# A change to a kernel

A Trainium2 kernel in Tile. Each change is traced through the code before it is run; then its result is given, and at the end why.

## The inputs

The reference program's inputs, by name, type and shape:

~~~text
x: float32 [16, 128, 256]
ctx_512: float32 [16, 128, 128]
itok_BxS2xS_0_7: int32 [16, 128, 128]
L0_attn_Wq: float32 [256, 256]
L0_attn_bq: float32 [256]
L0_attn_Wk: float32 [256, 256]
L0_attn_bk: float32 [256]
L0_attn_Wv: float32 [256, 256]
L0_attn_bv: float32 [256]
L0_attn_Wo: float32 [256, 256]
L0_attn_bo: float32 [256]
L0_xattn_proj_in: float32 [8, 512, 256]
L0_xattn_proj_out: float32 [8, 256, 512]
L0_ffn_weight: float32 [256, 256]
~~~

## The kernel

This version passes the check below.

~~~python
from contextlib import ExitStack
import concourse.bass as bass
import concourse.tile as tile
from concourse import mybir
from concourse.bass import ts
from concourse.masks import make_identity
from concourse._compat import with_exitstack
F32 = mybir.dt.float32
BF16 = mybir.dt.bfloat16
I32 = mybir.dt.int32
AF = mybir.ActivationFunctionType
ALU = mybir.AluOpType
AX = mybir.AxisListType
P = 128
MASKED = -1e30
TAKEN = -3e38
MAGIC = 12582912.0
def view(ap, offset, dims):
    return bass.AP(ap.tensor, ap.offset + offset, [ap.ap[0], *dims])
@with_exitstack
def decoder_kernel(ctx: ExitStack, tc: tile.TileContext, i: dict, out: bass.AP):
    nc = tc.nc
    NB, S, D = 16, 128, 256
    NH, DH, TOPK = 16, 16, 32
    E, DFF = 8, 512
    SIZES = (1, 1, 2, 2, 2, 2, 2, 2, 2)
    FIRST = [sum(SIZES[:t]) for t in range(len(SIZES))]
    NT = len(SIZES)
    TB = max(SIZES)
    T = TB * S
    DC = D // P
    FC = DFF // P
    HC = NH // DC
    NQ = S // 16
    SCALE = 1.0 / (DH ** 0.5)
    const = ctx.enter_context(tc.tile_pool(name="const", bufs=1))
    wts = ctx.enter_context(tc.tile_pool(name="wts", bufs=1))
    b1 = ctx.enter_context(tc.tile_pool(name="b1", bufs=1))
    b2 = ctx.enter_context(tc.tile_pool(name="b2", bufs=2))
    b3 = ctx.enter_context(tc.tile_pool(name="b3", bufs=3))
    PS = bass.MemoryType.PSUM
    ps = ctx.enter_context(tc.tile_pool(name="ps", bufs=4, space=PS))
    psh = ctx.enter_context(tc.tile_pool(name="psh", bufs=2, space=PS))
    pso = ctx.enter_context(tc.tile_pool(name="pso", bufs=2, space=PS))
    def psum(name, dtype=F32):
        return ps.tile([P, 512], dtype, tag="ps", name=name)
    def load(t, q):
        n, toks = SIZES[t], slice(FIRST[t] * S, (FIRST[t] + SIZES[t]) * S)
        xT = b2.tile([P, DC, T], F32, tag="xT", name=f"xT{t}")
        q.dma_start(xT[:, :, : n * S], i["xT"][:, toks].rearrange("(c p) s -> p c s", p=P))
        x = b3.tile([P, TB, D], F32, tag="x", name=f"x{t}")
        nc.sync.dma_start(x[:, :n], i["x"][toks, :].rearrange("(b p) d -> p b d", p=P))
        return xT, x
    def load_gates(t):
        n, bs = SIZES[t], slice(FIRST[t], FIRST[t] + SIZES[t])
        w = b3.tile([P, TB, S], F32, tag="ctx", name=f"ctx{t}")
        nc.sync.dma_start(w[:, :n], i["ctx_512"][bs].rearrange("b k s -> k b s"))
        k = b3.tile([P, TB, S], I32, tag="tok", name=f"tok{t}")
        nc.sync.dma_start(k[:, :n], i["itok"][bs].rearrange("b k s -> k b s"))
        return w, k
    def weight(name, loads):
        w = wts.tile([P, DC, D], F32, tag=name, name=name)
        src = i[name].rearrange("(c p) o -> p c o", p=P)
        for q, cols in loads:
            q.dma_start(w[:, :, cols], src[:, :, cols])
        return w
    bq = const.tile([P, DC], F32, name="bq")
    bk = const.tile([P, DC], F32, name="bk")
    nc.scalar.dma_start(bq, i["bq"])
    nc.scalar.dma_start(bk, i["bk"])
    wqT = weight("WqT", [(nc.sync, ts(0, P))])
    wkT = weight("WkT", [(nc.scalar, ts(0, P))])
    tc.keep_in_program_order(nc.scalar.preload_act_table_set("natural_log_exp_and_others"))
    loaded = load(0, nc.sync)
    for w, name in ((wqT, "WqT"), (wkT, "WkT")):
        nc.sync.dma_start(w[:, :, ts(1, P)], i[name].rearrange("(c p) o -> p c o", p=P)[:, :, ts(1, P)])
    wvT = weight("WvT", [(nc.sync, slice(0, D))])
    bv = const.tile([P, D], F32, name="bv")
    bo = const.tile([P, D], F32, name="bo")
    nc.scalar.dma_start(bv, i["bv"].partition_broadcast(P))
    nc.scalar.dma_start(bo, i["bo"].partition_broadcast(P))
    next_loaded = load(1, nc.sync)
    woT = weight("WoT", [(nc.sync, slice(0, D))])
    gates0 = load_gates(0)
    hada = wts.tile([P, P], F32, name="hada")
    wf = wts.tile([P, DC, D], F32, tag="Wf", name="Wf")
    w_in = wts.tile([P, E, DC, DFF], F32, name="w_in")
    w_out = wts.tile([P, E, FC, D], F32, name="w_out")
    def load_experts(es):
        for e in es:
            nc.sync.dma_start(w_in[:, e], i["w_in"][e].rearrange("(c p) d -> p c d", p=P))
            nc.sync.dma_start(w_out[:, e], i["w_out"][e].rearrange("(c p) d -> p c d", p=P))
    load_experts(range(0, 3))
    hmask = const.tile([P, HC], F32, name="hmask")
    nc.gpsimd.memset(hmask, 1.0)
    for base, step in ((0, 1), (DH - 1, -1)):
        nc.gpsimd.affine_select(
            out=hmask, in_=hmask, compare_op=ALU.is_ge, fill=0.0, base=base, pattern=[[-DH * step, HC]],
            channel_multiplier=step,
        )
    cm8 = const.tile([P, HC, 16], F32, name="cm8")
    nc.gpsimd.memset(cm8, 0.0)
    nc.gpsimd.affine_select(
        out=cm8, in_=cm8, compare_op=ALU.is_ge, fill=MASKED, base=0, pattern=[[-16, HC], [-1, 16]], channel_multiplier=1
    )
    nc.gpsimd.affine_select(
        out=cm8, in_=cm8, compare_op=ALU.is_ge, fill=0.0, base=0, pattern=[[-16, HC], [0, 16]], channel_multiplier=1
    )
    cmask = const.tile([P, 16], F32, name="cmask")
    nc.vector.tensor_reduce(cmask, cm8.rearrange("p h k -> p k h"), AX.X, ALU.add)
    ident = const.tile([P, P], F32, name="ident")
    make_identity(nc, ident)
    ident16 = const.tile([P, P], BF16, name="ident16")
    nc.gpsimd.tensor_copy(ident16, ident)
    def buffers(shape, n, name):
        return [const.tile(shape, F32, name=f"{name}{k}") for k in range(n)]
    wks = buffers([P, 768], 3, "wk")
    exs = buffers([P, 768], 2, "ex")
    pTs = buffers([P, HC, S], 2, "pT")
    vms = buffers([P, NH, 64], 4, "vm")
    qblks = buffers([P, TB, NQ, HC, 16], 2, "qblk")
    for eng, z in (
        (nc.vector, wks[0]), (nc.scalar, exs[0]), (nc.gpsimd, vms[0]), (nc.gpsimd, wks[1]), (nc.gpsimd, exs[1]),
        (nc.gpsimd, pTs[0]), (nc.gpsimd, vms[1]), (nc.gpsimd, pTs[1]), (nc.gpsimd, wks[2]),
        (nc.gpsimd, qblks[0][:, 1]), (nc.gpsimd, qblks[1][:, 1]), (nc.gpsimd, vms[2]), (nc.gpsimd, vms[3]),
    ):
        if eng is nc.scalar:
            eng.activation(z, wqT[:, 0, 0:1].to_broadcast(z.shape), AF.Copy, scale=0.0)
        else:
            eng.memset(z, 0.0)
    def room(n):
        return 64 * n if n < 4 else 256 + 128 * (n - 4)
    def keys(n):
        return slice(room(n), room(n) + 16 * (n + 1))
    def layernorm(dst, src, name):
        n = src.shape[1]
        mv = b2.tile([P, TB, 2], F32, tag="mv", name=f"mv_{name}")
        for b in range(n):
            st = b2.tile([P, 6], F32, tag="st", name=f"st_{name}_{b}")
            nc.vector.bn_stats(st, src[:, b])
            nc.vector.bn_aggr(mv[:, b], st)
        var = b2.tile([P, TB], F32, tag="var", name=f"var_{name}")[:, :n]
        nc.gpsimd.tensor_scalar(var, mv[:, :n, 1], 1e-5, None, ALU.add)
        rstd = b2.tile([P, TB], F32, tag="rstd", name=f"rstd_{name}")[:, :n]
        nc.scalar.activation(rstd, var, AF.Ln)
        nc.scalar.activation(rstd, rstd, AF.Exp, scale=-0.5)
        nc.gpsimd.tensor_tensor(var, var, rstd, ALU.mult)
        nc.gpsimd.tensor_tensor(var, var, rstd, ALU.mult)
        nc.gpsimd.tensor_scalar(var, var, -0.5, 1.5, ALU.mult, ALU.add)
        nc.gpsimd.tensor_tensor(rstd, rstd, var, ALU.mult)
        for b in range(n):
            nc.vector.tensor_scalar(
                dst[:, b], src[:, b], mv[:, b, 0:1], rstd[:, b : b + 1], ALU.subtract, ALU.mult
            )
    def queries_keys(t, c, xT):
        n = SIZES[t]
        pp = psum(f"pqk{t}_{c}").rearrange("p (w s) -> p w s", w=2)
        for j, w in enumerate((wqT, wkT)):
            for cc in range(DC):
                nc.tensor.matmul(
                    pp[:, j, : n * S], w[:, cc, ts(c, P)], xT[:, cc, : n * S], start=cc == 0, stop=cc == DC - 1
                )
        kT = b3.tile([P, TB, S], F32, tag="kT", name=f"kT{t}_{c}")
        qblk = qblks[(t * DC + c) % len(qblks)]
        ins = None
        if t == 0:
            for h in range(HC):
                nc.vector.tensor_scalar(
                    qblk[:, 0, :, h], pp[:, 0, :S].rearrange("p (m q) -> p m q", q=16), bq[:, c : c + 1],
                    hmask[:, h : h + 1], ALU.add, ALU.mult,
                )
        else:
            qT = b2.tile([P, TB, S], F32, tag="qT", name=f"qT{t}_{c}")
            nc.scalar.activation(
                qT[:, :n], pp[:, 0, : n * S].rearrange("p (b s) -> p b s", b=n), AF.Identity, bias=bq[:, c : c + 1]
            )
        nc.scalar.activation(
            kT[:, :n], pp[:, 1, : n * S].rearrange("p (b s) -> p b s", b=n), AF.Identity, bias=bk[:, c : c + 1]
        )
        if t:
            for h in range(HC):
                ins = nc.sync.dma_start(
                    qblk[ts(h, DH), :n, :, h].rearrange("p b m q -> p (b m) q"),
                    qT[ts(h, DH), :n].rearrange("p b (m q) -> p (b m) q", q=16),
                )
        return qblk, kT, ins
    def values(t, xT, x):
        for b in range(SIZES[t]):
            pv = psum(f"pv{t}_{b}")
            for c in range(DC):
                nc.tensor.matmul(pv[:, :D], xT[:, c, ts(b, S)], wvT[:, c], start=c == 0, stop=c == DC - 1)
            nc.vector.tensor_tensor(
                view(vms[(FIRST[t] + b) % len(vms)], 0, [[256, 4], [80, 4], [1, DH]]),
                pv[:, :D].rearrange("p (g h d) -> p g h d", g=4, h=4),
                bv.rearrange("p (g h d) -> p g h d", g=4, h=4),
                ALU.add,
            )
            nc.gpsimd.tensor_tensor(x[:, b], x[:, b], bo, ALU.add)
    def attn_scores(n, qblk, kT, b):
        hi, lo = psum(f"psh{n}"), psum(f"psl{n}")
        for m in range(NQ):
            dst = hi[:, ts(m - 4, 128)] if m >= 4 else lo[:, ts(m, 64)]
            nc.tensor.matmul(
                dst, qblk[:, b, m].rearrange("p h q -> p (h q)"), kT[:, b, : 128 if m >= 4 else 64], start=True, stop=True
            )
        sc = b2.tile([P, 768], F32, tag="sc", name=f"sc{n}")
        for cols, src, start, step in ((slice(0, 256), lo[:, :256], 0, 80), (slice(256, 768), hi, 320, 144)):
            nc.scalar.copy(sc[:, cols], src)
            d = view(sc, start, [[step, 4], [1, 16]])
            nc.gpsimd.tensor_tensor(d, d, cmask.unsqueeze(1).to_broadcast([P, 4, 16]), ALU.add)
        return sc
    def attn_weights(n, sc):
        wk, ex = wks[n % len(wks)], exs[n % len(exs)]
        m8 = b2.tile([P, NQ, TOPK], F32, tag="m8", name=f"m8{n}")
        nb = b2.tile([P, NQ], F32, tag="nb", name=f"nb{n}")
        z = b2.tile([P, NQ], F32, tag="z", name=f"z{n}")
        for r in range(TOPK // 8):
            left = wk if r else sc
            for m in range(0 if r == 0 else 2, NQ):
                nc.vector.max(m8[:, m, ts(r, 8)], left[:, keys(m)])
            if r == 0:
                nc.vector.tensor_scalar(nb, m8[:, :, 0], -SCALE, None, ALU.mult)
                for m in range(NQ):
                    nc.scalar.activation(
                        ex[:, keys(m)], sc[:, keys(m)], AF.Exp, bias=nb[:, m : m + 1], scale=SCALE,
                        accum_out=z[:, m : m + 1] if m < 2 else None,
                    )
            for m in range(2, NQ):
                nc.vector.match_replace(wk[:, keys(m)], m8[:, m, ts(r, 8)], left[:, keys(m)], TAKEN)
            yield
        d8 = b2.tile([P, NQ - 2, TOPK], F32, tag="d8", name=f"d8{n}")
        (nc.gpsimd if n > 3 else nc.vector).tensor_tensor(
            d8, m8[:, 2:], m8[:, 2:, 0:1].to_broadcast([P, NQ - 2, TOPK]), ALU.subtract
        )
        nc.scalar.activation(d8, d8, AF.Exp, scale=SCALE)
        nc.vector.tensor_reduce(z[:, 2:], d8, AX.X, ALU.add)
        rz = b2.tile([P, NQ], F32, tag="rz", name=f"rz{n}")
        nc.vector.reciprocal(rz, z)
        for m in range(2, NQ):
            nc.vector.tensor_scalar(
                wk[:, keys(m)], wk[:, keys(m)], TAKEN, rz[:, m : m + 1], ALU.is_equal, ALU.mult
            )
        nc.gpsimd.tensor_tensor(
            wk[:, 0:128].rearrange("p (m k) -> p m k", m=2),
            ex[:, 0:128].rearrange("p (m k) -> p m k", m=2),
            rz[:, 0:2].unsqueeze(2).to_broadcast([P, 2, 64]),
            ALU.mult,
        )
        nc.gpsimd.tensor_tensor(wk[:, 128:768], wk[:, 128:768], ex[:, 128:768], ALU.mult)
        yield
    def attn_apply(n, vm, oT, c, b):
        p = wks[n % len(wks)]
        hi, lo = psum(f"pth{n}"), psum(f"ptl{n}")
        for m in range(4):
            nc.tensor.transpose(lo[0:64, ts(m, P)], p[:, room(m) : room(m) + 64], ident)
        for m in range(4, NQ):
            nc.tensor.transpose(hi[:, ts(m - 4, P)], p[:, room(m) : room(m) + 128], ident)
        pT = pTs[n % len(pTs)]
        nc.scalar.copy(
            view(pT[0:64], 0, [[16, 4], [S, HC], [1, 16]]),
            lo[0:64].rearrange("p (m h q) -> p m h q", m=4, h=HC),
        )
        nc.scalar.copy(
            view(pT, 64, [[16, 4], [S, HC], [1, 16]]), hi.rearrange("p (m h q) -> p m h q", m=4, h=HC)
        )
        av = psum(f"pav{n}")
        for k in range(4):
            for g in range(2):
                h = 4 * g + k
                nc.tensor.matmul(
                    av[ts(g, 64), :S], vm[:, c * HC + h], pT[:, h], start=k == 0, stop=k == 3
                )
        nc.scalar.copy(oT[:, c, ts(b, S)], av[:, :S])
    def attn_end(t, oT, x):
        n = SIZES[t]
        r = b1.tile([P, TB, D], F32, tag="r", name=f"r1_{t}")
        py = psum(f"py{t}").rearrange("p (b d) -> p b d", b=TB)
        for b in range(n):
            for c in range(DC):
                nc.tensor.matmul(py[:, b], oT[:, c, ts(b, S)], woT[:, c], start=c == 0, stop=c == DC - 1)
        nc.vector.tensor_tensor(r[:, :n], py[:, :n], x[:, :n], ALU.add)
        x1 = b2.tile([P, TB, D], F32, tag="x1", name=f"x1_{t}")
        layernorm(x1[:, :n], r[:, :n], f"a{t}")
        return x1
    def transposed(t, x1):
        n = SIZES[t]
        x1T = b2.tile([P, DC, T], F32, tag="x1T", name=f"x1T{t}")
        pt = psum(f"px1{t}").rearrange("p (c s) -> p c s", c=DC)
        for b in range(n):
            for c in range(DC):
                nc.tensor.transpose(pt[:, c, ts(b, S)], x1[:, b, ts(c, P)], ident)
        nc.scalar.copy(x1T[:, :, : n * S], pt[:, :, : n * S])
        return x1T
    gates = {}
    def token_gates(t):
        n, (w, tok) = SIZES[t], gate_inputs.pop(t)
        tf = b1.tile([P, TB, S], F32, tag="tf", name=f"tf{t}")
        nc.gpsimd.tensor_copy(tf[:, :n], tok[:, :n])
        pg = psum(f"pg{t}").rearrange("p (a b s) -> p a b s", a=2, b=TB)
        for b in range(n):
            nc.tensor.transpose(pg[:, 0, b], w[:, b], ident)
            nc.tensor.transpose(pg[:, 1, b], tf[:, b], ident)
        wt = b1.tile([P, 2, TB, S], F32, tag="wt", name=f"wt{t}")
        nc.scalar.copy(wt[:, :, :n], pg[:, :, :n])
        gates[t] = gate = b2.tile([P, TB, E], F32, tag="gate", name=f"gate{t}")
        yield
        for e in range(E):
            for b in range(n):
                junk = b2.tile([P, S], F32, tag="junk", name=f"junk{t}_{b}_{e}")
                nc.vector.scalar_tensor_tensor(
                    junk, wt[:, 1, b], float(e), wt[:, 0, b], ALU.is_equal, ALU.mult,
                    accum_out=gate[:, b, e : e + 1],
                )
            if e % 2:
                yield
    def experts(t, x1, x1T, acc):
        n = SIZES[t]
        up_cost, down_cost = 0.2 + 0.8 * n, 1.8
        def down(e, hT):
            po = pso.tile([P, TB, D], F32, tag="po", name=f"po{t}_{e}")
            for b in range(n):
                for f in range(FC):
                    nc.tensor.matmul(
                        po[:, b], hT[:, f, ts(b, S)], w_out[:, e, f], start=f == 0, stop=f == FC - 1
                    )
                nc.vector.scalar_tensor_tensor(
                    acc[:, b], po[:, b], gates[t][:, b, e : e + 1], (acc if e else x1)[:, b], ALU.mult, ALU.add
                )
                yield down_cost
        waiting = None
        for e in range(E):
            hT = b2.tile([P, FC, T], F32, tag="hT", name=f"hT{t}_{e}")
            for k in range(FC // 2):
                ph = psh.tile([P, 2, T], F32, tag="ph", name=f"ph{t}_{e}_{k}")
                for f in range(2):
                    for c in range(DC):
                        nc.tensor.matmul(
                            ph[:, f, : n * S], w_in[:, e, c, ts(2 * k + f, P)], x1T[:, c, : n * S],
                            start=c == 0, stop=c == DC - 1,
                        )
                nc.scalar.activation(hT[:, ts(k, 2), : n * S], ph[:, :, : n * S], AF.Relu)
                yield up_cost
            if waiting:
                yield from down(*waiting)
            waiting = (e, hT)
            yield None
        yield from down(*waiting)
    def cost(n):
        return E * (2 * (0.2 + 0.8 * n) + 1.8 * n)
    wfT = wts.tile([P, DC, D], BF16, name="wfT")
    wfs = wts.tile([P, D], F32, name="wfs")
    def ternary():
        nc.sync.dma_start(hada, i["hada"][0:P, 0:P])
        nc.sync.dma_start(wf, i["Wf"].rearrange("(c p) o -> p c o", p=P))
        for c in range(DC):
            s = b2.tile([P, 1], F32, tag="ws", name=f"ws{c}")
            nc.vector.tensor_reduce(s, wf[:, c], AX.X, ALU.add, apply_absolute_value=True)
            nc.vector.tensor_scalar(s, s, 1.0 / D, 1e-5, ALU.mult, ALU.max)
            rs = b2.tile([P, 1], F32, tag="wrs", name=f"wrs{c}")
            nc.vector.reciprocal(rs, s)
            up = b1.tile([P, D], F32, tag="t1", name=f"wup{c}")
            nc.vector.tensor_scalar(up, wf[:, c], rs, 0.5, ALU.mult, ALU.is_gt)
            lo = b1.tile([P, D], F32, tag="t2", name=f"wlo{c}")
            nc.vector.tensor_scalar(lo, wf[:, c], rs, -0.5, ALU.mult, ALU.is_lt)
            tern = b1.tile([P, D], BF16, tag="tern", name=f"tern{c}")
            nc.vector.tensor_tensor(tern, up, lo, ALU.subtract)
            pt = psum(f"pwf{c}", BF16)
            for k in range(DC):
                nc.tensor.transpose(pt[:, ts(k, P)], tern[:, ts(k, P)], ident16)
            nc.scalar.copy(wfT[:, :, ts(c, P)], pt[:, :D].rearrange("p (c s) -> p c s", c=DC))
            pw = psum(f"pws{c}")
            nc.tensor.matmul(pw[:, :P], s.to_broadcast([P, P]), ident, start=True, stop=True)
            nc.scalar.copy(wfs[:, ts(c, P)], pw[:, :P])
    def ffn(t, b0, n, acc, last, tiles):
        tag = f"{t}_{b0}"
        eng = nc.vector if last else nc.gpsimd
        def tmp(name, tg, dtype=F32):
            if name not in tiles:
                tiles[name] = b1.tile([P, TB, D], dtype, tag=tg, name=f"{name}{t}")
            return tiles[name][:, b0 : b0 + n]
        x2 = tmp("x2", "x2")
        layernorm(x2, acc[:, b0 : b0 + n], f"e{tag}")
        sd = tmp("sd", "t1")
        for c, op in enumerate((ALU.add, ALU.subtract)):
            eng.tensor_tensor(sd[:, :, ts(c, P)], x2[:, :, 0:P], x2[:, :, P:D], op)
        yield
        pt = psum(f"psd{tag}").rearrange("p (b d) -> p b d", b=TB)
        for b in range(n):
            for c in range(DC):
                nc.tensor.transpose(pt[:, b, ts(c, P)], sd[:, b, ts(c, P)], ident)
        sdT = tmp("sdT", "t2")
        nc.scalar.copy(sdT, pt[:, :n])
        yield
        px = psum(f"pxh{tag}").rearrange("p (b d) -> p b d", b=TB)
        for b in range(n):
            for c in range(DC):
                nc.tensor.matmul(px[:, b, ts(c, P)], sdT[:, b, ts(c, P)], hada, start=True, stop=True)
        xh = tmp("xh", "xh")
        nc.scalar.copy(xh, px[:, :n])
        yield
        s = b2.tile([P, TB], F32, tag="qs", name=f"qs{tag}")[:, :n]
        nc.vector.tensor_reduce(s, xh, AX.X, ALU.max, apply_absolute_value=True)
        nc.vector.tensor_scalar(s, s, 1e-5, 1.0 / 7.0, ALU.max, ALU.mult)
        rs = b2.tile([P, TB], F32, tag="qrs", name=f"qrs{tag}")[:, :n]
        nc.vector.reciprocal(rs, s)
        q = tmp("q", "t1")
        for b in range(n):
            nc.vector.tensor_scalar(q[:, b], xh[:, b], rs[:, b : b + 1], MAGIC, ALU.mult, ALU.add)
        nc.vector.tensor_scalar(q, q, MAGIC, 7.0, ALU.subtract, ALU.min)
        qi = tmp("qi", "qi", BF16)
        nc.vector.tensor_scalar(qi, q, -8.0, None, ALU.max)
        yield
        pq = psum(f"pq{tag}", BF16).rearrange("p (b d) -> p b d", b=TB)
        for b in range(n):
            for c in range(DC):
                nc.tensor.transpose(pq[:, b, ts(c, P)], qi[:, b, ts(c, P)], ident16)
        qT = tmp("qiT", "qiT", BF16)
        nc.scalar.copy(qT, pq[:, :n])
        yield
        pf = psum(f"pf{tag}").rearrange("p (b d) -> p b d", b=TB)
        y = tmp("y", "t2")
        for b in range(n):
            for c in range(DC):
                nc.tensor.matmul(pf[:, b], qT[:, b, ts(c, P)], wfT[:, c], start=c == 0, stop=c == DC - 1)
            nc.vector.scalar_tensor_tensor(y[:, b], pf[:, b], s[:, b : b + 1], wfs, ALU.mult, ALU.mult)
        eng.tensor_tensor(x2, y, x2, ALU.add)
        layernorm(y, x2, f"f{tag}")
        toks = slice((FIRST[t] + b0) * S, (FIRST[t] + b0 + n) * S)
        nc.sync.dma_start(out[toks, :].rearrange("(b p) d -> p b d", p=P), y)
        yield
    units = [(t, c, b) for t in range(NT) for c in range(DC) for b in range(SIZES[t])]
    inputs, qk, outs, scores = {0: loaded, 1: next_loaded}, {}, {}, {}
    gate_inputs = {0: gates0}
    small, todo = [], []
    projected = []
    def project(u):
        if u >= len(units) or units[u][:2] in projected:
            return
        t, c, _ = units[u]
        projected.append((t, c))
        *qk[t, c], ins = queries_keys(t, c, inputs[t][0])
        if c == 0:
            values(t, *inputs[t])
        if c == 0 and 0 < t < NT - 1:
            inputs[t + 1] = load(t + 1, nc.sync)
        if (t, c) == (1, 1):
            with tc.issue_after(ins.ins):
                load_experts(range(3, E))
        if c == DC - 1 and t < NT - 1:
            gate_inputs[t + 1] = load_gates(t + 1)
    def score(u):
        if u < len(units):
            t, c, b = units[u]
            scores[u] = attn_scores(u, *qk[t, c], b)
    def attention():
        project(0)
        score(0)
        project(1)
        before = [lambda: None, lambda: None]
        for u, (t, c, b) in enumerate(units):
            if (c, b) == (0, 0):
                outs[t] = b2.tile([P, DC, T], F32, tag="oT", name=f"oT{t}")
            if u < DC * SIZES[0]:
                project(u + 2)
            if u == 1:
                score(2)
            else:
                before.insert(2, lambda: (project(u + 2), score(u + 1)))
            for k, _ in enumerate(attn_weights(u, scores.pop(u))):
                yield
                if k < len(before):
                    before[k]()
            last = c == DC - 1 and b == SIZES[t] - 1
            before = after(u, t, c, b, last)
            if last:
                small.append((t, token_gates(t)))
        for step in before:
            step()
    def after(u, t, c, b, last):
        at = {}
        def products():
            attn_apply(u, vms[(FIRST[t] + b) % len(vms)], outs[t], c, b)
        def end():
            at["x1"] = attn_end(t, outs[t], inputs[t][1])
        def turn():
            todo.append((t, at["x1"], transposed(t, at["x1"])))
        return [products, end, turn] if last else [products, lambda: None]
    def rest():
        ready = None
        for t in range(NT):
            while not todo:
                yield None
            _, x1, x1T = todo.pop(0)
            while small and small[0][0] <= t:
                for _ in small.pop(0)[1]:
                    pass
            acc = b2.tile([P, TB, D], F32, tag="acc", name=f"acc{t}")
            for c in experts(t, x1, x1T, acc):
                if c is None:
                    if ready:
                        next(ready, None)
                else:
                    yield c
            if t < NT - 1:
                ready = ffn(t, 0, SIZES[t], acc, False, {})
        tiles = {}
        ends = [ffn(t, b, 1, acc, True, tiles) for b in range(SIZES[t])]
        while ends:
            for f in list(ends):
                if next(f, 0) == 0:
                    ends.remove(f)
        yield 0.0
    def pace(k):
        k -= steps_of[0]
        got = 0.0
        for t in range(1, NT):
            part = min(max(k, 0), steps_of[t])
            got += cost(SIZES[t - 1]) * part / steps_of[t]
            k -= steps_of[t]
        return got
    work = rest()
    done = 0.0
    steps_of = [5 * DC * n for n in SIZES]
    count = 0
    for _ in attention():
        count += 1
        if small and next(small[0][1], 0) == 0:
            small.pop(0)
        while done < pace(count - 4):
            c = next(work)
            if c is None:
                break
            done += c
        if count == 20:
            ternary()
    for _ in work:
        pass
def kernel(**inputs):
    import numpy as np
    import concourse.bacc as bacc
    from concourse.bass_utils import run_bass_kernel_spmd
    a = {k: np.asarray(v) for k, v in inputs.items()}
    D, P_ = 256, 128
    x = a["x"].reshape(-1, D)
    h = np.array([[1.0]])
    while h.shape[0] < D:
        h = np.block([[h, h], [h, -h]])
    laid = {
        "x": x,
        "xT": x.T,
        "ctx_512": a["ctx_512"],
        "itok": a["itok_BxS2xS_0_7"],
        "WqT": a["L0_attn_Wq"].T,
        "WkT": a["L0_attn_Wk"].T,
        "WvT": a["L0_attn_Wv"].T,
        "WoT": a["L0_attn_Wo"].T,
        "bq": a["L0_attn_bq"].reshape(2, P_).T,
        "bk": a["L0_attn_bk"].reshape(2, P_).T,
        "bv": a["L0_attn_bv"],
        "bo": a["L0_attn_bo"],
        "w_in": a["L0_xattn_proj_in"].transpose(0, 2, 1),
        "w_out": a["L0_xattn_proj_out"].transpose(0, 2, 1),
        "Wf": a["L0_ffn_weight"],
        "hada": (h / np.sqrt(D)).astype(np.float32),
    }
    nc = bacc.Bacc("TRN2", target_bir_lowering=False, num_devices=1)
    arrays, args = {}, {}
    for name, v in laid.items():
        v = np.ascontiguousarray(v)
        arrays[f"in_{name}"] = v
        args[name] = nc.dram_tensor(f"in_{name}", v.shape, mybir.dt.from_np(v.dtype), kind="ExternalInput").ap()
    out = nc.dram_tensor("out_y", x.shape, F32, kind="ExternalOutput").ap()
    with tile.TileContext(nc) as tc:
        decoder_kernel(tc, args, out)
    r = run_bass_kernel_spmd(nc, [arrays], core_ids=[0])
    return r.results[0]["out_y"].reshape(a["x"].shape)
~~~

## The check

Each version is built for the chip and then run in the instruction-level simulator with its race detector on. The run must end, and the outputs must be finite and agree with the reference within bounds. A version can fail by a data race, a semaphore race, a deadlock, NaN or inf, wrong values, a read of memory that it has not written, or a refusal by the build. The simulator fills memory that was never written with NaN and refuses most reads of bytes that still belong to an earlier tile. Tile gives a tile its slot at its first write; tiles of one tag take their slots in the order in which the code first writes them, while other ready work may be reordered; a deadlock over slots is found when the kernel is built.

## Change 1, to the kernel above

~~~diff
--- before.py
+++ after.py
@@ -120,7 +120,7 @@
     vms = buffers([P, NH, 64], 4, "vm")
     qblks = buffers([P, TB, NQ, HC, 16], 2, "qblk")
     for eng, z in (
-        (nc.vector, wks[0]), (nc.scalar, exs[0]), (nc.gpsimd, vms[0]), (nc.gpsimd, wks[1]), (nc.gpsimd, exs[1]),
+        (nc.vector, qblks[1][:, 0]), (nc.vector, wks[0]), (nc.scalar, exs[0]), (nc.gpsimd, vms[0]), (nc.gpsimd, wks[1]), (nc.gpsimd, exs[1]),
         (nc.gpsimd, pTs[0]), (nc.gpsimd, vms[1]), (nc.gpsimd, pTs[1]), (nc.gpsimd, wks[2]),
         (nc.gpsimd, qblks[0][:, 1]), (nc.gpsimd, qblks[1][:, 1]), (nc.gpsimd, vms[2]), (nc.gpsimd, vms[3]),
     ):
@@ -132,7 +132,7 @@
         return 64 * n if n < 4 else 256 + 128 * (n - 4)
     def keys(n):
         return slice(room(n), room(n) + 16 * (n + 1))
-    def layernorm(dst, src, name):
+    def layernorm(dst, src, name, eng=nc.gpsimd):
         n = src.shape[1]
         mv = b2.tile([P, TB, 2], F32, tag="mv", name=f"mv_{name}")
         for b in range(n):
@@ -140,14 +140,14 @@
             nc.vector.bn_stats(st, src[:, b])
             nc.vector.bn_aggr(mv[:, b], st)
         var = b2.tile([P, TB], F32, tag="var", name=f"var_{name}")[:, :n]
-        nc.gpsimd.tensor_scalar(var, mv[:, :n, 1], 1e-5, None, ALU.add)
+        eng.tensor_scalar(var, mv[:, :n, 1], 1e-5, None, ALU.add)
         rstd = b2.tile([P, TB], F32, tag="rstd", name=f"rstd_{name}")[:, :n]
         nc.scalar.activation(rstd, var, AF.Ln)
         nc.scalar.activation(rstd, rstd, AF.Exp, scale=-0.5)
-        nc.gpsimd.tensor_tensor(var, var, rstd, ALU.mult)
-        nc.gpsimd.tensor_tensor(var, var, rstd, ALU.mult)
-        nc.gpsimd.tensor_scalar(var, var, -0.5, 1.5, ALU.mult, ALU.add)
-        nc.gpsimd.tensor_tensor(rstd, rstd, var, ALU.mult)
+        eng.tensor_tensor(var, var, rstd, ALU.mult)
+        eng.tensor_tensor(var, var, rstd, ALU.mult)
+        eng.tensor_scalar(var, var, -0.5, 1.5, ALU.mult, ALU.add)
+        eng.tensor_tensor(rstd, rstd, var, ALU.mult)
         for b in range(n):
             nc.vector.tensor_scalar(
                 dst[:, b], src[:, b], mv[:, b, 0:1], rstd[:, b : b + 1], ALU.subtract, ALU.mult
@@ -163,7 +163,7 @@
         kT = b3.tile([P, TB, S], F32, tag="kT", name=f"kT{t}_{c}")
         qblk = qblks[(t * DC + c) % len(qblks)]
         ins = None
-        if t == 0:
+        if (t, c) == (0, 0):
             for h in range(HC):
                 nc.vector.tensor_scalar(
                     qblk[:, 0, :, h], pp[:, 0, :S].rearrange("p (m q) -> p m q", q=16), bq[:, c : c + 1],
@@ -177,7 +177,7 @@
         nc.scalar.activation(
             kT[:, :n], pp[:, 1, : n * S].rearrange("p (b s) -> p b s", b=n), AF.Identity, bias=bk[:, c : c + 1]
         )
-        if t:
+        if (t, c) != (0, 0):
             for h in range(HC):
                 ins = nc.sync.dma_start(
                     qblk[ts(h, DH), :n, :, h].rearrange("p b m q -> p (b m) q"),
@@ -200,7 +200,7 @@
         hi, lo = psum(f"psh{n}"), psum(f"psl{n}")
         for m in range(NQ):
             dst = hi[:, ts(m - 4, 128)] if m >= 4 else lo[:, ts(m, 64)]
-            nc.tensor.matmul(
+            ins = nc.tensor.matmul(
                 dst, qblk[:, b, m].rearrange("p h q -> p (h q)"), kT[:, b, : 128 if m >= 4 else 64], start=True, stop=True
             )
         sc = b2.tile([P, 768], F32, tag="sc", name=f"sc{n}")
@@ -208,7 +208,7 @@
             nc.scalar.copy(sc[:, cols], src)
             d = view(sc, start, [[step, 4], [1, 16]])
             nc.gpsimd.tensor_tensor(d, d, cmask.unsqueeze(1).to_broadcast([P, 4, 16]), ALU.add)
-        return sc
+        return sc, ins
     def attn_weights(n, sc):
         wk, ex = wks[n % len(wks)], exs[n % len(exs)]
         m8 = b2.tile([P, NQ, TOPK], F32, tag="m8", name=f"m8{n}")
@@ -240,15 +240,16 @@
             nc.vector.tensor_scalar(
                 wk[:, keys(m)], wk[:, keys(m)], TAKEN, rz[:, m : m + 1], ALU.is_equal, ALU.mult
             )
-        nc.gpsimd.tensor_tensor(
+        eng = nc.gpsimd if n > 1 else nc.vector
+        eng.tensor_tensor(
             wk[:, 0:128].rearrange("p (m k) -> p m k", m=2),
             ex[:, 0:128].rearrange("p (m k) -> p m k", m=2),
             rz[:, 0:2].unsqueeze(2).to_broadcast([P, 2, 64]),
             ALU.mult,
         )
-        nc.gpsimd.tensor_tensor(wk[:, 128:768], wk[:, 128:768], ex[:, 128:768], ALU.mult)
-        yield
-    def attn_apply(n, vm, oT, c, b):
+        eng.tensor_tensor(wk[:, 128:768], wk[:, 128:768], ex[:, 128:768], ALU.mult)
+        yield
+    def attn_turn(n):
         p = wks[n % len(wks)]
         hi, lo = psum(f"pth{n}"), psum(f"ptl{n}")
         for m in range(4):
@@ -263,6 +264,8 @@
         nc.scalar.copy(
             view(pT, 64, [[16, 4], [S, HC], [1, 16]]), hi.rearrange("p (m h q) -> p m h q", m=4, h=HC)
         )
+    def attn_apply(n, vm, oT, c, b):
+        pT = pTs[n % len(pTs)]
         av = psum(f"pav{n}")
         for k in range(4):
             for g in range(2):
@@ -317,14 +320,14 @@
         n = SIZES[t]
         up_cost, down_cost = 0.2 + 0.8 * n, 1.8
         def down(e, hT):
-            po = pso.tile([P, TB, D], F32, tag="po", name=f"po{t}_{e}")
             for b in range(n):
+                po = pso.tile([P, 512], F32, tag="po", name=f"po{t}_{e}_{b}")[:, :D]
                 for f in range(FC):
                     nc.tensor.matmul(
-                        po[:, b], hT[:, f, ts(b, S)], w_out[:, e, f], start=f == 0, stop=f == FC - 1
+                        po, hT[:, f, ts(b, S)], w_out[:, e, f], start=f == 0, stop=f == FC - 1
                     )
                 nc.vector.scalar_tensor_tensor(
-                    acc[:, b], po[:, b], gates[t][:, b, e : e + 1], (acc if e else x1)[:, b], ALU.mult, ALU.add
+                    acc[:, b], po, gates[t][:, b, e : e + 1], (acc if e else x1)[:, b], ALU.mult, ALU.add
                 )
                 yield down_cost
         waiting = None
@@ -379,7 +382,7 @@
                 tiles[name] = b1.tile([P, TB, D], dtype, tag=tg, name=f"{name}{t}")
             return tiles[name][:, b0 : b0 + n]
         x2 = tmp("x2", "x2")
-        layernorm(x2, acc[:, b0 : b0 + n], f"e{tag}")
+        layernorm(x2, acc[:, b0 : b0 + n], f"e{tag}", eng)
         sd = tmp("sd", "t1")
         for c, op in enumerate((ALU.add, ALU.subtract)):
             eng.tensor_tensor(sd[:, :, ts(c, P)], x2[:, :, 0:P], x2[:, :, P:D], op)
@@ -424,7 +427,7 @@
                 nc.tensor.matmul(pf[:, b], qT[:, b, ts(c, P)], wfT[:, c], start=c == 0, stop=c == DC - 1)
             nc.vector.scalar_tensor_tensor(y[:, b], pf[:, b], s[:, b : b + 1], wfs, ALU.mult, ALU.mult)
         eng.tensor_tensor(x2, y, x2, ALU.add)
-        layernorm(y, x2, f"f{tag}")
+        layernorm(y, x2, f"f{tag}", eng)
         toks = slice((FIRST[t] + b0) * S, (FIRST[t] + b0 + n) * S)
         nc.sync.dma_start(out[toks, :].rearrange("(b p) d -> p b d", p=P), y)
         yield
@@ -439,7 +442,7 @@
         t, c, _ = units[u]
         projected.append((t, c))
         *qk[t, c], ins = queries_keys(t, c, inputs[t][0])
-        if c == 0:
+        if c == 0 and t:
             values(t, *inputs[t])
         if c == 0 and 0 < t < NT - 1:
             inputs[t + 1] = load(t + 1, nc.sync)
@@ -451,7 +454,10 @@
     def score(u):
         if u < len(units):
             t, c, b = units[u]
-            scores[u] = attn_scores(u, *qk[t, c], b)
+            scores[u], ins = attn_scores(u, *qk[t, c], b)
+            if u == 0:
+                with tc.issue_after(ins.ins):
+                    values(0, *inputs[0])
     def attention():
         project(0)
         score(0)
@@ -484,7 +490,8 @@
             at["x1"] = attn_end(t, outs[t], inputs[t][1])
         def turn():
             todo.append((t, at["x1"], transposed(t, at["x1"])))
-        return [products, end, turn] if last else [products, lambda: None]
+        steps = [lambda: attn_turn(u), products]
+        return steps + [end, turn] if last else steps
     def rest():
         ready = None
         for t in range(NT):
~~~

### Trace

1. The hunks in order.
- Init list: adds a vector memset of `qblks[1][:, 0]`.
- `layernorm`: gains `eng`, default gpsimd, for five small operations on `var` and `rstd`.
- `queries_keys`: only (0,0) keeps the masked vector path. (0,1) now uses `qT` (tag "qT") and eight sync DMAs into `qblks[1]`.
- `attn_scores`: also returns its last matmul.
- `attn_weights`: the final products run on vector for n = 0 and 1.
- `attn_apply`: split into `attn_turn` (pth, ptl, pT) and `attn_apply` (pav, oT).
- `down`: one `po` of [P, 512] per b.
- `ffn`: passes `eng` to both layernorms.
- `project`/`score`: `values(0)` moves behind score 0, inside `issue_after`.
- `after`: steps are [turn, products] or [turn, products, end, turn].

2. Are the off-diagonal bytes of `qblks[1][:, 0]` written before score(1)? The DMAs write only `qblk[ts(h, DH), :n, :, h]`, that is 16 partitions per h. The other 112 partitions of each head column need zeros. The new pair `(nc.vector, qblks[1][:, 0])` sets all of b=0 first. `qblks[1][:, 1]` still has its gpsimd memset. For `qblks[0][:, 0]`, (0,0) writes every h over all 128 partitions, with hmask giving 0 off the block, and (1,0) then overwrites the diagonal only. Both buffers have complete backgrounds.

3. Does the DMA view hold for n=1? The source is `qT[ts(h, DH), :1]` as p, 8, 16. The destination is p, 8, 16 with m stride 128. Partitions come from dim 0 only. `qT` is filled with bias bq by the activation whose condition remains `else` of (0,0). The t=1 tile already has this shape. `ins` is used only at (1,1), where it is a DMA.

4. Is `qblks[1]` overwritten too soon? (1,1) is projected at u=1. score(1) was traced at u=0, k=2. For t=2, (2,0) is projected at u=2, k=2, and score(2) at the start of u=1. (2,1) comes at u=4, k=2; its predecessor's score(3) is at u=2, k=2. Reads precede rewrites in the trace each time, so Tile orders the WAR.

5. `values(0)` after score(0): is everything live? `inputs[0]` is `loaded`. xT2, which takes xT0's slot, is loaded in project(2) at u=0, later in the trace. vms[0] is consumed by products(0) at u=1, k=1. The ps order becomes pqk0_0, psl0, psh0, pv0_0, pqk0_1. `issue_after` adds edges from the two PE matmuls of pv0_0 to the last score matmul, which depends on nothing in values. No cycle forms. The gpsimd add on x0 is on another engine and gets no edge, but data tracking orders it before `attn_end(0)`.

6. Return values: `scores[u], ins = attn_scores(...)` unpacks the pair, and `scores.pop(u)` gives `sc` alone. `.ins` on a matmul result is used as on a DMA result; the printed lines do not show that return type.

7. Step positions. `attn_weights` yields five times, k = 0..4.
- u=0: [none, none, project+score(1)].
- u=1: [turn0, products0]; score(2) ran directly.
- u=2: [turn1, products1, project(4)+score(3), end, turn]: five entries, so all run.
- u=6: [turn5, products5, project(8)+score(7)].
- After the last unit, four entries run in the final loop.

The inserted lambda reads `u` within its own iteration, and the others bind `u` through `after`'s parameter. Nothing is dropped.

8. Products moved from k=0 to k=1. Is vm or wk clobbered first? values(3) writes vms[0] and vms[1] at u=6, k=2; products for batches 0 and 1 end by u=4. values(4) writes vms[2] and vms[3] at u=10, k=2; products(7) runs at u=8, k=1. `wks[n % 3]` is read by turn(n) during n+1 and rewritten at n+3. `pTs[n % 2]` is read at n+1, k=1 and rewritten at n+3, k=0.

9. `end` moved from before the insert to k=3. Does x suffer? x has three slots. At u=2, k=2, project(4) calls load(3), and x3 needs x0's slot. The last read of x0, in `attn_end(0)`, is now traced after it, at k=3. So the x3 DMA waits for a later-traced instruction. Is that a cycle? `attn_end(0)` needs oT0, woT and a ps slot for py0. In ps order, pqk2_0, pv2_0, pv2_1, psl3 and psh3 precede py0. They read xT2, wvT and the (1,1) projection, and are drained into kT2_0 (slot of kT0_1, last read by score(1)), qT, vms[2], vms[3] and sc3 (slot of sc1, read at u=1).

10. None of those touches x3. The (2,0) qblk DMAs are traced ahead of load(3) on sync, and (1,1)'s DMAs earlier still. xT3 takes xT1's slot, last read at (1,1), traced at u=1. No sync DMA traced behind x3 feeds `attn_end(0)`. Its output r is the first tile of its tag. The wait therefore resolves, costing only time. For x4, at u=6, k=2, the slot is x1's and `attn_end(1)` was traced at u=4, k=3; no inversion remains.

11. Other slots: ctx3 is loaded at u=4, k=2, and `token_gates(0)` was started during u=2. oT2's first write is products(4) at u=5, after oT0's read at u=2. The later `turn` delays `todo`. At a tile's fifth yield, `next(work)` may return None, the main loop breaks, and the work resumes next count. `while small and small[0][0] <= t` still finishes gates before experts.

12. `po`: 512 fp32 is 2 KiB, one bank, as before with TB·D = 512. ps 4 + psh 2 + pso 2 = 8 banks. Each b opens one group and closes it with f = 3, and vector drains it before the bank's next tile. Separate banks also keep the PE write for b=1 off the bank being drained, the collision hazard in the Trainium skill's PSUM page.

13. Could splitting turn from products jam ps? Expert and ffn work may enter between them, but pth and ptl are drained by the scalar copies inside `attn_turn`, and pav starts fresh. No ps tile is held across a yield.

14. Vector operands: wk, ex and rz are SBUF, start at partition 0, and share a quadrant. ex[0], ex[1], wk[0] and wk[1] are zeroed in full, so reading columns 128:768 meets no unwritten byte. In layernorm, `var`, `mv` and `rstd` are SBUF fp32, legal on vector. Arithmetic is unchanged. No new SBUF tag appears, so space does not grow.

15. Weighing: the riskiest access is x3 into x0's slot, ahead in trace of `attn_end(0)`; the ps chain up to py0 is independent of x3, which closes it. The new zero background is closed by the `qblks[1][:, 0]` memset. A small doubt stays on how the builder handles the inverted release and on `ins.ins` of a matmul. The forecast is a pass.

Verdict before the run: it passes the check (chance of passing: 86 in 100).

### Result

The version passed the check.

## Why change 1 passed

A near version read memory that it had not written, or went out of bounds:

~~~text
RuntimeError: Attempt to read data for sbuf tensor qblk1_151 (id: 41) accessed memory that's partially uninitialized
~~~

From that version to this one:

~~~diff
--- before.py
+++ after.py
@@ -121,5 +121,5 @@
     qblks = buffers([P, TB, NQ, HC, 16], 2, "qblk")
     for eng, z in (
-        (nc.vector, wks[0]), (nc.scalar, exs[0]), (nc.gpsimd, vms[0]), (nc.gpsimd, wks[1]), (nc.gpsimd, exs[1]),
+        (nc.vector, qblks[1][:, 0]), (nc.vector, wks[0]), (nc.scalar, exs[0]), (nc.gpsimd, vms[0]), (nc.gpsimd, wks[1]), (nc.gpsimd, exs[1]),
         (nc.gpsimd, pTs[0]), (nc.gpsimd, vms[1]), (nc.gpsimd, pTs[1]), (nc.gpsimd, wks[2]),
         (nc.gpsimd, qblks[0][:, 1]), (nc.gpsimd, qblks[1][:, 1]), (nc.gpsimd, vms[2]), (nc.gpsimd, vms[3]),
~~~

The weak point is `qblks[1][:, 0]`. Its first use is projection (0,1). The kernel before the change took the `t == 0` path there: `tensor_scalar` with `hmask` wrote all 128 partitions for every head, with zeros off the diagonal block.

Change 1 narrows that path to `(t, c) == (0, 0)`. The DMAs that replace it write only `qblk[ts(h, DH), :n, :, h]`, which is 16 partitions per head and leaves 112 unwritten. `attn_scores` then reads `qblk[:, b, m]` over all partitions and heads. The added pair `(nc.vector, qblks[1][:, 0])` zeroes that half first, so the read finds zeros off the blocks. The other halves are covered by the masked write in (0,0) and by the two gpsimd memsets of `[:, 1]`.

The near version differs only by that pair. Its message names `qblk1_151` as "partially uninitialized". The message does not name the reader; it is likely a matmul of score(1), the first to read that buffer. The rule comes from the check and the message: every byte that such a matmul reads must have been written. The code supplies which bytes are missing.

The trace in hindsight. Step 2 decided it: it counted 112 unwritten partitions per head and closed them with the added memset, exactly what the near version lacks. Step 15 ranked the x3 slot wait above this risk, although the near run shows the memset to be the line whose removal fails. Steps 6 and 15 left open `ins.ins` on a matmul result, and step 15 the load of x3 traced ahead of `attn_end(0)`; these rest on unprinted builder behaviour. The pass settles that the build accepts both. How either behaves on a chip is not run.

To carry over. When a full-width masked write is replaced by block-wise DMAs into a buffer that a matmul reads whole, check that each half of each buffer gets its background zeros before its first read.
